# A change to a kernel

A Trainium2 kernel in raw Bass. Each change is traced through the code before it is run; then its result is given, and at the end why.

## The inputs

The reference program's inputs, by name, type and shape:

~~~text
x: float32 [1, 2048, 256]
ctx_768: float32 [1, 1601, 192]
g_xattn: float32 [1]
g_ffn: float32 [1]
L0_xattn_Wq: float32 [256, 256]
L0_xattn_bq: float32 [256]
L0_xattn_Wk: float32 [192, 256]
L0_xattn_bk: float32 [256]
L0_xattn_Wv: float32 [192, 256]
L0_xattn_bv: float32 [256]
L0_xattn_Wo: float32 [256, 256]
L0_xattn_bo: float32 [256]
L0_ffn_router_W: float32 [2, 256, 6]
L0_ffn_router_b: float32 [2, 6]
L0_ffn_gate_bias: float32 [2, 6]
L0_ffn_exp_Wup: float32 [6, 256, 256]
L0_ffn_exp_bup: float32 [6, 256]
L0_ffn_exp_Wg: float32 [6, 256, 256]
L0_ffn_exp_bg: float32 [6, 256]
L0_ffn_exp_Wdown: float32 [6, 256, 256]
L0_ffn_exp_bdown: float32 [6, 256]
L0_ffn_share_Wup: float32 [256, 512]
L0_ffn_share_bup: float32 [512]
L0_ffn_share_Wg: float32 [256, 256]
L0_ffn_share_bg: float32 [256]
L0_ffn_share_Wdown: float32 [256, 256]
L0_ffn_share_bdown: float32 [256]
L0_ffn_norm_w: float32 [2, 256]
~~~

## The kernel

This version passes the check below. Parts that the changes do not touch are left out, as marked.

~~~python
from contextlib import ExitStack
import numpy as np
import concourse.bass as bass
from concourse import mybir
F32 = mybir.dt.float32
F32R = mybir.dt.float32r
ALU = mybir.AluOpType
ACT = mybir.ActivationFunctionType
AX = mybir.AxisListType
P = 128
D = 256
C = D // P
NTOK = 2048
TILES = NTOK // P
GROUP = 512
NG = NTOK // GROUP
TG = GROUP // P
DC = 192
DR = DC - P
A, B, E, A_LO = 0, 1, 2, 3
Y, Y_LO, YB, YE = 0, 1, 2, 3
PASSES = ((A, Y), (A, Y_LO), (A_LO, Y), (B, YB), (E, YE))
ONE_HI, ONE_LO = 64, 96
KEYS = 1601
KPAD = KEYS + 1
KB = (KEYS + P - 1) // P
KROWS = [min(P, KEYS - b * P) for b in range(KB)]
SB = [(0, 512), (512, 1024), (1024, 1536), (1536, KPAD)]
TGRP = [range(0, 4), range(4, 8), range(8, 12), range(12, 13)]
NE = 6
ROUNDS = 2
UNITS = 2 + NE
GROUPS = ROUNDS * NG
SCALE = 1.0 / float(np.sqrt(D // 8))
LN_EPS = 1e-5
RMS_EPS = 1e-6
WQ, WK, WV, WO = 0, C * D, C * D + C * 3 * P, C * D + 2 * C * 3 * P
WA = WO + C * D
NW = 22
WCHUNK = NW * 2 * D // TILES
BQ, BU = 0, 2
BG = BU + 2 * UNITS
BDN = BG + 2 * UNITS
NWC = BDN + 2
NCOL = NWC + 2 * GROUPS
R_RB = 0
R_GB = R_RB + NE * GROUPS
R_G = R_GB + NE * GROUPS
NROW = R_G + 2
W_HI, W_LO, W_HI2 = 0, 32, 64
R_HI = 96
def up_index(k):
    return k if k < 2 else 4 + 3 * (k - 2)
def gate_index(k):
    return 2 if k < 2 else 5 + 3 * (k - 2)
def down_index(k):
    return 3 if k < 2 else 6 + 3 * (k - 2)
def wait(eng, sem, value):
    if isinstance(value, int) and value <= 0:
        return
    eng.wait_ge(sem, value)
def build(nc, x, ctxT, w_att, b_o, w_ffn, cols, rows, w_router, b_down, out):
    with ExitStack() as ctx:
        base = nc.sbuf_base
        place = [(base + 31) // 32 * 32]
        def at(name, shape, dt, offset):
            return nc.alloc_sbuf_tensor_at(name, shape, dt, offset=offset)
        def sb(name, shape, dt=F32):
            size = 4 * int(np.prod(shape[1:]))
            t = at(name, shape, dt, place[0])
            place[0] += (size + 31) // 32 * 32
            return t
        sems = {}
        def sem(name):
            sems[name] = ctx.enter_context(nc.semaphore(name))
            return sems[name]
# ... lines 77 to 101 left out
        yk = sb("yk", [P, 4, KPAD], F32R)
# ... lines 103 to 126 left out
        y_raw = sb("y_raw", [P, 2, KPAD])
# ... lines 128 to 130 left out
        wa_raw = sb("wa_raw", [P, WA])
# ... lines 132 to 169 left out
        ps = ctx.enter_context(nc.psum_tensor("ps", [P, 8, 512], F32))
        ld_cols, ld_rows, ld_small, ld_bo = sem("ld_cols"), sem("ld_rows"), sem("ld_small"), sem("ld_bo")
        ld_wqk, ld_wvo = sem("ld_wqk"), sem("ld_wvo")
# ... lines 173 to 175 left out
        zeroed, const, tg_done, ones_done = sem("zeroed"), sem("const"), sem("tg_done"), sem("ones_done")
        wa_split_hi, wa_split_lo = sem("wa_split_hi"), sem("wa_split_lo")
        y_split_hi, y_split_lo = sem("y_split_hi"), sem("y_split_lo")
        wqk_mm, wqk_act, wqk_dve = sem("wqk_mm"), sem("wqk_act"), sem("wqk_dve")
        zb_mm, zb_dve, bq_hi, bq_lo = sem("zb_mm"), sem("zb_dve"), sem("bq_hi"), sem("bq_lo")
        wvo_mm, wvo_act, wvo_dve, wvo_sum, wvo_e = (sem(n) for n in ("wvo_mm", "wvo_act", "wvo_dve", "wvo_sum", "wvo_e"))
        ye_one, y_ones = sem("ye_one"), sem("y_ones")
        ln_st, ln_ag, ln_var, ln_rs, ln_done = sem("ln_st"), sem("ln_ag"), sem("ln_var"), sem("ln_rs"), sem("ln_done")
        lnT_mm, lnT_act, lnT_dve = sem("lnT_mm"), sem("lnT_act"), sem("lnT_dve")
        z_mm, z_act = sem("z_mm"), sem("z_act")
        v_mm, v_act, v_dve = sem("v_mm"), sem("v_act"), sem("v_dve")
        w_done, wh_act, wh_done = sem("w_done"), sem("wh_act"), sem("wh_done")
        zs_32, zs_hi, zs_lo = sem("zs_32"), sem("zs_hi"), sem("zs_lo")
        s_mm, s_max, s_neg, s_max4, s_exp = sem("s_mm"), sem("s_max"), sem("s_neg"), sem("s_max4"), sem("s_exp")
        t_mm, t_act, t_dve = sem("t_mm"), sem("t_act"), sem("t_dve")
        o_mm, o_inv, o_sc, o_x2, o_keep, o_bn, o_ag, o_var, o_rs, o_n = (sem(n) for n in (
            "o_mm", "o_inv", "o_sc", "o_x2", "o_keep", "o_bn", "o_ag", "o_var", "o_rs", "o_n"))
        n_mm, n_act = sem("n_mm"), sem("n_act")
# ... lines 194 to 204 left out
        def f(ap):
            return ap.bitcast(F32)
        SCORE = [0, 1, 2, 3]
        TBANK = [4, 5]
        OBANK, XBANK = 6, 7
        HB, GB, DB, BB, RB = [0, 1], [2, 3], [4, 5], 6, 7
# ... lines 211 to 214 left out
        V_AFTER = {1: range(0, 7), 2: range(7, KB)}
# ... lines 216 to 223 left out
        def bank_of(*job):
            return jobs.index(job) % 8
        def bank_free(eng, *job):
            before = jobs.index(job) - 8
            if before >= 0:
                kind, *which = jobs[before]
                eng.wait_ge(*freed[kind](*which))
        block = ctx.enter_context(nc.Block())
        @block.sync
        def _(sp):
            xt = x.rearrange("(t p) d -> p t d", p=P)
            def load_x(g):
                sp.dma_start(x2[:, TG * g:TG * g + TG, :], xt[:, TG * g:TG * g + TG, :]).then_inc(ld_x[g], 16)
            load_x(0)
            sp.dma_start(wa_raw[:, 0:WV], w_att[:, 0:WV]).then_inc(ld_wqk, 16)
            sp.dma_start(colp[:], cols).then_inc(ld_cols, 16)
            sp.dma_start(wa_raw[:, WV:WA], w_att[:, WV:WA]).then_inc(ld_wvo, 16)
            sp.dma_start(bo_rows[:], b_o).then_inc(ld_bo, 16)
            load_x(1)
            for b, (lo, hi) in enumerate(SB):
                hi = min(hi, KEYS)
                sp.dma_start(y_raw[:, :, lo:hi], ctxT[:, :, lo:hi]).then_inc(ld_y[b], 16)
            load_x(2)
            load_x(3)
            sp.dma_start(rowp[:], rows.broadcast_to([P, NROW])).then_inc(ld_rows, 16)
            sp.dma_start(wr_raw[:], w_router).then_inc(ld_small, 16)
            sp.wait_ge(zeroed, 1)
            for p0 in (W_HI, W_LO, W_HI2):
                sp.dma_start(bd_raw[p0:p0 + NE, :], b_down).then_inc(ld_small, 16)
            sp.dma_start(stage[:], w_ffn[:, 0:WCHUNK]).then_inc(ld_w, 16)
            with sp.Fori(1, TILES) as m:
                sp.wait_ge(w_done, m)
                sp.dma_start(stage[:], w_ffn[:, bass.ds(m * WCHUNK, WCHUNK)]).then_inc(ld_w, 16)
            ot = out.rearrange("(t p) d -> p t d", p=P)
            for g in range(NG):
                sp.wait_ge(f_dve, TG * (g + 1))
                sp.dma_start(ot[:, TG * g:TG * g + TG, :], x2[:, TG * g:TG * g + TG, :]).then_inc(out_done, 16)
            sp.wait_ge(out_done, 16 * NG)
        @block.gpsimd
        def _(pool):
            nc.gpsimd.memset(bd_raw[:], 0.0).then_inc(zeroed, 1)
            nc.gpsimd.memset(y_raw[:, :, KEYS:KPAD], 0.0).then_inc(zeroed, 1)
            nc.gpsimd.memset(ident[:], 0.0).then_inc(zeroed, 1)
            nc.gpsimd.memset(tri[:], 0.0).then_inc(zeroed, 1)
            nc.gpsimd.memset(wp[:], 0.0).then_inc(zeroed, 1)
            nc.gpsimd.memset(half[:], -0.5).then_inc(const, 1)
            pool.wait_ge(zeroed, 5)
            nc.gpsimd.affine_select(out=ident[:], in_=ident[:], compare_op=ALU.not_equal, fill=1.0,
                                    base=0, pattern=[[-1, P]], channel_multiplier=1).then_inc(const, 1)
            nc.gpsimd.affine_select(out=tri[:], in_=tri[:], compare_op=ALU.is_ge, fill=1.0,
                                    base=0, pattern=[[-1, NE], [1, NE]], channel_multiplier=0).then_inc(const, 1)
            def ln_root(g):
                pool.wait_ge(ln_var, g + 1)
                t = slice(TG * g, TG * g + TG)
                nc.gpsimd.tensor_tensor(rstd[:, t], var[:, t], half[:].broadcast_to([P, TG]), ALU.pow).then_inc(ln_rs, 1)
            pool.wait_ge(const, 2)
            nc.gpsimd.tensor_tensor(ones_col[:], ident[:, ONE_HI:ONE_HI + 1], ident[:, ONE_LO:ONE_LO + 1], ALU.add).then_inc(ye_one, 1)
            ln_root(0)
            pool.wait_ge(ye_one, 1)
            pool.wait_ge(ln_rs, 1)
            nc.gpsimd.tensor_copy(yk[DR:P, YE, :], ones_col[DR:P, :].broadcast_to([DR, KPAD])).then_inc(y_ones, 1)
            pool.wait_ge(y_ones, 1)
            for g in range(1, NG):
                ln_root(g)
            def attention_rstd(t):
                pool.wait_ge(o_var, t + 1)
                nc.gpsimd.tensor_tensor(rstd[:, bass.ds(t, 1)], var[:, bass.ds(t, 1)], half[:], ALU.pow).then_inc(o_rs, 1)
            def split_z(t):
                nc.gpsimd.tensor_copy(z32[:, A:B + 1, :], state[:, :, bass.ds(t * P, P)]).then_inc(zs_32, 1)
                nc.gpsimd.tensor_copy(z32[:, E, :], z_e[:, bass.ds(t * P, P)]).then_inc(zs_32, 1)
                pool.wait_ge(zs_32, 2 * t + 2)
                pool.wait_ge(zs_hi, 2 * t + 2)
                nc.gpsimd.tensor_tensor(zt[:, A_LO, :], z32[:, A, :], f(zt[:, A, :]), ALU.subtract).then_inc(zs_lo, 1)
                pool.wait_ge(zs_lo, 3 * t + 1)
                nc.gpsimd.tensor_tensor(zt[DR:P, B, :], z32[DR:P, B, :], f(zt[DR:P, B, :]), ALU.subtract).then_inc(zs_lo, 1)
                pool.wait_ge(zs_lo, 3 * t + 2)
                row = slice(ONE_LO, ONE_LO + 1)
                nc.gpsimd.tensor_tensor(zt[row, E, :], z32[row, E, :], f(zt[row, E, :]), ALU.subtract).then_inc(zs_lo, 1)
                pool.wait_ge(zs_lo, 3 * t + 3)
            pool.wait_ge(z_act, 3)
            split_z(0)
            pool.wait_ge(ld_small, 64)
            wr = "p u c e -> p (u c e)"
            nc.gpsimd.tensor_copy(wr_hi[:].rearrange(wr), wr_raw[:]).then_inc(wh_done, 1)
            nc.gpsimd.tensor_copy(bd_hi[:], bd_raw[:]).then_inc(wh_done, 1)
            pool.wait_ge(wh_done, 2)
            nc.gpsimd.tensor_tensor(wr_lo[:].rearrange(wr), wr_raw[:], f(wr_hi[:]).rearrange(wr), ALU.subtract).then_inc(const, 1)
            nc.gpsimd.tensor_copy(bd[0:W_HI2, :], f(bd_hi[0:W_HI2, :])).then_inc(const, 1)
            pool.wait_ge(const, 5)
            nc.gpsimd.tensor_tensor(bd[W_HI2:P, :], bd_raw[W_HI2:P, :], f(bd_hi[W_HI2:P, :]), ALU.subtract).then_inc(const, 1)
# ... lines 314 to 322 left out
            def split_input(u):
                lo = (u % NG) * GROUP
                pool.wait_ge(xs_act, u + 1)
                nc.gpsimd.tensor_tensor(xs_lo[:], state[:, :, bass.ds(lo, GROUP)], f(xs_hi[:]),
                                        ALU.subtract).then_inc(xs_pool, 1)
            def norm(u):
                for c in range(C):
                    pool.wait_ge(sqh_act, C * u + c + 1)
                    nc.gpsimd.tensor_tensor(sq_lo[:], sq[:], f(sq_hi[:]), ALU.subtract).then_inc(sq_pool, 1)
                pool.wait_ge(ms_dve, u + 1)
                nc.gpsimd.tensor_tensor(root[:], msum[:], half[:].broadcast_to([P, TG]), ALU.pow).then_inc(ms_pool, 1)
# ... lines 334 to 341 left out
        def _(act):
# ... lines 343 to 348 left out
            def ln_high(g):
                for c in range(C):
                    act.wait_ge(lnT_mm, C * g + c + 1)
                    nc.scalar.copy(ln_hi[:, g % 2, c, :], ps[:, bank_of("T", g, c), :]).then_inc(lnT_act, 1)
            def z_out(g):
                for part in (A, B, E):
                    act.wait_ge(z_mm, 3 * g + part + 1)
                    columns = slice(GROUP * g, GROUP * g + GROUP)
                    nc.scalar.activation(z_e[:, columns] if part == E else state[:, part, columns], ps[:, bank_of("z", g, part), :],
                                         ACT.Identity, bias=zbias[:, part:part + 1]).then_inc(z_act, 1)
            def y_high(b):
                lo, hi = SB[b]
                act.wait_ge(ld_y[b], 16)
                nc.scalar.copy(yk[:, Y, lo:hi], y_raw[:, 0, lo:hi]).then_inc(y_split_hi, 1)
                nc.scalar.copy(yk[:, YB, lo:hi], y_raw[:, 1, lo:hi]).then_inc(y_split_hi, 1)
            def z_high(t):
                wait(act, s_mm, 4 * t)
                wait(act, zs_lo, 3 * t)
                nc.scalar.copy(zt[:, A:B + 1, :], state[:, :, bass.ds(t * P, P)]).then_inc(zs_hi, 1)
                nc.scalar.copy(zt[:, E, :], z_e[:, bass.ds(t * P, P)]).then_inc(zs_hi, 1)
# ... lines 369 to 395 left out
            def exponent(t):
                act.wait_ge(s_neg, t + 1)
                wait(act, t_mm, 4 * t)
                nc.scalar.activation(prob[:, 0:KEYS], ps[:, 0:4, :].rearrange("p b n -> p (b n)")[:, 0:KEYS], ACT.Exp,
                                     bias=negm[:, 0:1], scale=SCALE,
                                     accum_out=rsum[:, bass.ds(t, 1)]).then_inc(s_exp, 1)
            def high_halves(t):
                for i, grp in enumerate(TGRP):
                    act.wait_ge(t_mm, 4 * t + i + 1)
                    n, k0 = len(grp) * P, grp[0] * P
                    rows = KROWS[grp[0]]
                    nc.scalar.copy(pT_hi[0:rows, k0:k0 + n], ps[0:rows, TBANK[i % 2], 0:n]).then_inc(t_act, 1)
            def to_state(t):
                act.wait_ge(n_mm, t + 1)
                nc.scalar.copy(state[:, :, bass.ds(t * P, P)],
                               ps[:, XBANK, 0:D].rearrange("p (c n) -> p c n", c=C)).then_inc(n_act, 1)
            def weights_high(t):
                act.wait_ge(ld_w, 16 * (t + 1))
                nc.scalar.copy(w_hi[:, bass.ds(t * WCHUNK, WCHUNK)], stage[:]).then_inc(wh_act, 1)
            act.wait_ge(v_dve, KB)
            act.wait_ge(z_act, 3 * NG)
            act.wait_ge(const, 6)
            exponent(0)
            z_high(1)
            high_halves(0)
            weights_high(0)
            exponent(1)
            z_high(2)
            with act.Fori(1, TILES - 2) as t:
                high_halves(t)
                to_state(t - 1)
                weights_high(t)
                exponent(t + 1)
                z_high(t + 2)
            high_halves(TILES - 2)
            to_state(TILES - 3)
            weights_high(TILES - 2)
            exponent(TILES - 1)
            high_halves(TILES - 1)
            weights_high(TILES - 1)
            to_state(TILES - 2)
            to_state(TILES - 1)
            def input_high(u):
                wait(act, u_mm, 2 * UNITS * u)
                wait(act, d_mm, (UNITS - 1) * (u - 1))
                nc.scalar.copy(xs_hi[:], state[:, :, bass.ds((u % NG) * GROUP, GROUP)]).then_inc(xs_act, 1)
            def after_up(u, k):
                for c in range(C):
                    n = 2 * UNITS * u + 2 * k + c
                    act.wait_ge(u_mm, n + 1)
                    wait(act, a_mul, n + 1 - 4)
                    wait(act, g_mm, 2 * UNITS * u + 2 * (k - 2) + 2)
                    bias = colp[:, BU + 2 * k + c:BU + 2 * k + c + 1]
                    nc.scalar.activation(h32[:, k % 2, c, :], ps[:, HB[c], :], ACT.Identity, bias=bias).then_inc(u_act, 1)
                    nc.scalar.activation(h_hi[:, k % 2, c, :], ps[:, HB[c], :], ACT.Identity, bias=bias).then_inc(u_act, 1)
            def after_gate(u, k):
                for c in range(C):
                    n = 2 * UNITS * u + 2 * k + c
                    act.wait_ge(g_mm, n + 1)
                    wait(act, a_mul, n + 1 - 2)
                    nc.scalar.activation(sg[:, c, :], ps[:, GB[c], :], ACT.Silu,
                                         bias=colp[:, BG + 2 * k + c:BG + 2 * k + c + 1]).then_inc(g_act, 1)
            def square(u, c):
                act.wait_ge(y_dve, C * u + c + 1)
                if c:
                    act.wait_ge(ss_mm, C * u + c)
                nc.scalar.activation(sq[:], state[:, c, bass.ds((u % NG) * GROUP, GROUP)], ACT.Square).then_inc(sq_act, 1)
                act.wait_ge(sq_act, C * u + c + 1)
                nc.scalar.copy(sq_hi[:], sq[:]).then_inc(sqh_act, 1)
            def root_transposed(u):
                act.wait_ge(rT_mm, u + 1)
                nc.scalar.copy(rT[:], ps[:, RB, :]).then_inc(rT_act, 1)
            def group(u, first=False, last=False):
                for k in range(UNITS):
                    if k < UNITS - 1:
                        after_up(u, k + 1)
                    elif not last:
                        after_up(u + 1, 0)
                    after_gate(u, k)
                    if k == 0:
                        act.wait_ge(r_tanh, 2 * u + 1)
                        nc.scalar.activation(rt_w[:], rt_w[:], ACT.Tanh, scale=0.5).then_inc(r_tanh, 1)
                    if k == 1:
                        act.wait_ge(wT_mm, u + 1)
                        wait(act, d_mm, 7 * u)
                        nc.scalar.copy(wT[:], ps[:, RB, :]).then_inc(wT_act, 1)
                    if k in (1, 2) and not first:
                        square(u - 1, k - 1)
                    if k == 6 and not first:
                        root_transposed(u - 1)
                    if k == UNITS - 2 and not last:
                        input_high(u + 1)
            act.wait_ge(o_mm, TILES)
            act.wait_ge(n_mm, TILES)
            act.wait_ge(w_done, TILES)
            input_high(0)
            after_up(0, 0)
            group(0, first=True)
            with act.Fori(1, GROUPS - 1) as u:
                group(u)
            group(GROUPS - 1, last=True)
            for c in range(C):
                square(GROUPS - 1, c)
            root_transposed(GROUPS - 1)
        @block.vector
        def _(dve):
# ... lines 502 to 509 left out
            def weights_low_att(parts):
                for n, part in parts:
                    dve.wait_ge(wa_split_hi, n + 1)
                    nc.vector.tensor_tensor(wa_lo[:, part], wa_raw[:, part], f(wa_hi[:, part]), ALU.subtract).then_inc(wa_split_lo, 1)
            weights_low_att(((0, slice(WQ, WK)), (1, slice(WK, WV))))
            def stats(g):
                dve.wait_ge(ld_x[g], 16)
                for t in range(TG * g, TG * g + TG):
                    nc.vector.bn_stats(bn6[:, t, :], x2[:, t, :]).then_inc(ln_st, 1)
                dve.wait_ge(ln_st, TG * (g + 1))
                for t in range(TG * g, TG * g + TG):
                    nc.vector.bn_aggr(mv[:, t, :], bn6[:, t, :]).then_inc(ln_ag, 1)
                dve.wait_ge(ln_ag, TG * (g + 1))
                nc.vector.tensor_scalar(var[:, TG * g:TG * g + TG], mv[:, TG * g:TG * g + TG, 1], LN_EPS, None,
                                        ALU.add).then_inc(ln_var, 1)
            def normalize(g):
                dve.wait_ge(ln_rs, g + 1)
                wait(dve, lnT_mm, C * g)
                for i in range(TG):
                    t = TG * g + i
                    nc.vector.tensor_scalar(ln_xn[:, i, :], x2[:, t, :], mv[:, t, 0:1], rstd[:, t:t + 1],
                                            ALU.subtract, ALU.mult).then_inc(ln_done, 1)
            def ln_low(g):
                for c in range(C):
                    dve.wait_ge(lnT_act, C * g + c + 1)
                    nc.vector.tensor_tensor(ln_lo[:, g % 2, c, :], ps[:, bank_of("T", g, c), :], f(ln_hi[:, g % 2, c, :]),
                                            ALU.subtract).then_inc(lnT_dve, 1)
            dve.wait_ge(ld_cols, 16)
            bq = colp[:, BQ:BQ + C].unsqueeze(2)
            nc.vector.tensor_copy(bq2[:, :, 0:1], bq).then_inc(bq_hi, 1)
            dve.wait_ge(bq_hi, 1)
            nc.vector.tensor_tensor(bq2[:, :, 1:2], bq, f(bq2[:, :, 0:1]), ALU.subtract).then_inc(bq_lo, 1)
            stats(0)
            for m in range(C):
                dve.wait_ge(wqk_act, m + 1)
                nc.vector.tensor_tensor(wqk_lo[:, m, :], ps[:, bank_of("wqk", m), 0:3 * P], f(wqk_hi[:, m, :]),
                                        ALU.subtract).then_inc(wqk_dve, 1)
            normalize(0)
            dve.wait_ge(zb_mm, 1)
# ... lines 549 to 552 left out
            ln_low(0)
            def y_low(b):
                lo, hi = SB[b]
                dve.wait_ge(y_split_hi, 2 * b + 1)
                nc.vector.tensor_tensor(yk[:, Y_LO, lo:hi], y_raw[:, 0, lo:hi], f(yk[:, Y, lo:hi]),
                                        ALU.subtract).then_inc(y_split_lo, 1)
                dve.wait_ge(y_split_hi, 2 * b + 2)
                nc.vector.tensor_tensor(yk[0:DR, YE, lo:hi], y_raw[0:DR, 1, lo:hi], f(yk[0:DR, YB, lo:hi]),
                                        ALU.subtract).then_inc(y_split_lo, 1)
            normalize(1)
            y_low(0)
            dve.wait_ge(wvo_act, 1)
            nc.vector.tensor_tensor(wvo[:, A_LO, :], ps[:, bank_of("wvo", A), 0:D], f(wvo[:, A, :]), ALU.subtract).then_inc(wvo_dve, 1)
            dve.wait_ge(wvo_act, 2)
            nc.vector.tensor_tensor(wvo[DR:P, B, :], ps[DR:P, bank_of("wvo", B), 0:D], f(wvo[DR:P, B, :]),
                                    ALU.subtract).then_inc(wvo_dve, 1)
            dve.wait_ge(wvo_mm, 3)
            dve.wait_ge(ld_bo, 16)
            nc.vector.tensor_tensor(vo[:], ps[:, bank_of("wvo", E), 0:D], bo_rows[:], ALU.add).then_inc(wvo_sum, 1)
            dve.wait_ge(wvo_sum, 1)
            nc.vector.tensor_copy(wvo[:, E, :], vo[:]).then_inc(wvo_e, 1)
            dve.wait_ge(wvo_e, 1)
            row = slice(ONE_LO, ONE_LO + 1)
            nc.vector.tensor_tensor(wvo[row, E, :], vo[row, :], f(wvo[row, E, :]), ALU.subtract).then_inc(wvo_dve, 1)
            ln_low(1)
            for b in range(1, len(SB)):
                y_low(b)
            stats(2)
            normalize(2)
            stats(3)
            for g in range(1, NG):
                if g > 1:
                    for b in V_AFTER.get(g - 1, ()):
                        r = KROWS[b]
                        dve.wait_ge(v_act, b + 1)
                        nc.vector.tensor_tensor(v_lo[0:r, b, :], ps[0:r, bank_of("V", b), 0:D], f(v_hi[0:r, b, :]),
                                                ALU.subtract).then_inc(v_dve, 1)
                if g + 1 < NG:
                    ln_low(g + 1)
                if g + 2 < NG:
                    normalize(g + 2)
            def weights_low(t):
                part = bass.ds(t * WCHUNK, WCHUNK)
                dve.wait_ge(wh_act, t + 1)
                nc.vector.tensor_tensor(w_lo[:, part], stage[:], f(w_hi[:, part]), ALU.subtract).then_inc(w_done, 1)
            def bank_max(t, b):
                lo, hi = SB[b]
                dve.wait_ge(s_mm, 4 * t + b + 1)
                nc.vector.tensor_reduce(bmax[:, b:b + 1], ps[:, SCORE[b], 0:min(hi, KEYS) - lo], AX.X,
                                        ALU.max).then_inc(s_max, 1)
            def neg_max(t):
                dve.wait_ge(s_max, 4 * t + 4)
                nc.vector.tensor_reduce(bmax[:, 0:1], bmax[:, 0:4], AX.X, ALU.max).then_inc(s_max4, 1)
                dve.wait_ge(s_max4, t + 1)
                nc.vector.tensor_scalar(negm[:], bmax[:, 0:1], -SCALE, None, ALU.mult).then_inc(s_neg, 1)
            def low_half(t, i):
                grp = TGRP[i]
                n, k0, rows = len(grp) * P, grp[0] * P, KROWS[grp[0]]
                dve.wait_ge(t_act, 4 * t + i + 1)
                nc.vector.tensor_tensor(pT_lo[0:rows, k0:k0 + n], ps[0:rows, TBANK[i % 2], 0:n],
                                        f(pT_hi[0:rows, k0:k0 + n]), ALU.subtract).then_inc(t_dve, 1)
            def residual(t):
                one = bass.ds(t, 1)
                dve.wait_ge(s_exp, t + 1)
                nc.vector.reciprocal(rinv[:, one], rsum[:, one]).then_inc(o_inv, 1)
                dve.wait_ge(o_inv, t + 1)
                nc.vector.tensor_tensor(rinv[:, one], rinv[:, one], tanh_g[:, 0:1], ALU.mult).then_inc(o_sc, 1)
                dve.wait_ge(o_sc, t + 1)
                dve.wait_ge(o_mm, t + 1)
                row = x2[:, one, :].rearrange("p a n -> p (a n)")
                nc.vector.scalar_tensor_tensor(out=o_row[:], in0=ps[:, OBANK, 0:D], scalar=rinv[:, one], in1=row,
                                               op0=ALU.mult, op1=ALU.add).then_inc(o_x2, 1)
                dve.wait_ge(o_x2, t + 1)
                nc.vector.bn_stats(bn6[:, 0, :], o_row[:]).then_inc(o_bn, 1)
                dve.wait_ge(o_bn, t + 1)
                nc.vector.tensor_scalar(row, o_row[:], 1.0, None, ALU.mult).then_inc(o_keep, 1)
                nc.vector.bn_aggr(mv[:, 0, :], bn6[:, 0, :]).then_inc(o_ag, 1)
                dve.wait_ge(o_ag, t + 1)
                nc.vector.tensor_scalar(var[:, one], mv[:, 0, 1:2], LN_EPS, None, ALU.add).then_inc(o_var, 1)
            def normed(t):
                one = bass.ds(t, 1)
                dve.wait_ge(o_rs, t + 1)
                nc.vector.tensor_scalar(o_row[:], o_row[:], mv[:, 0, 0:1],
                                        rstd[:, one], ALU.subtract, ALU.mult).then_inc(o_n, 1)
            dve.wait_ge(tg_done, 2)
            for b in range(4):
                bank_max(0, b)
            neg_max(0)
            def attention_tile(t, first=False, last=False):
                low_half(t, 0)
                if not first:
                    residual(t - 1)
                low_half(t, 1)
                if not last:
                    bank_max(t + 1, 0)
                low_half(t, 2)
                if not first:
                    normed(t - 1)
                low_half(t, 3)
                if not last:
                    for b in range(1, 4):
                        bank_max(t + 1, b)
                    neg_max(t + 1)
                weights_low(t)
            attention_tile(0, first=True)
            with dve.Fori(1, TILES - 1) as t:
                attention_tile(t)
            attention_tile(TILES - 1, last=True)
            residual(TILES - 1)
            normed(TILES - 1)
            def h_low(u, k):
                for c in range(C):
                    n = 2 * UNITS * u + 2 * k + c
                    dve.wait_ge(u_act, 2 * n + 2)
                    nc.vector.tensor_tensor(h_lo[:, k % 2, c, :], h32[:, k % 2, c, :], f(h_hi[:, k % 2, c, :]),
                                            ALU.subtract).then_inc(u_dve, 1)
            def activated(u, k):
                for c in range(C):
# ... lines 671 to 689 left out
            CHAIN = 12
            def route_a(u):
                step = [0]
                def link(instruction):
                    step[0] += 1
                    instruction.then_inc(r_chain, 1)
                    dve.wait_ge(r_chain, CHAIN * u + step[0])
                def per_tile(row):
                    return rowp[:, bass.ds(row + u * NE, NE)].unsqueeze(1).broadcast_to([P, TG, NE])
# ... lines 699 to 716 left out
            def route_b(u):
                dve.wait_ge(r_tanh, 2 * u + 2)
                nc.vector.tensor_scalar(rt_w[:], rt_w[:], 0.5, 0.5, ALU.mult, ALU.add).then_inc(r_chain, 1)
                dve.wait_ge(r_chain, CHAIN * u + CHAIN - 1)
                nc.vector.tensor_tensor(rt_w[:], rt_w[:], rt_c[:], ALU.mult).then_inc(r_chain, 1)
                dve.wait_ge(r_chain, CHAIN * u + CHAIN)
                nc.vector.tensor_copy(rt_h[:], rt_w[:]).then_inc(r_dve, 1)
                dve.wait_ge(r_dve, 2 * u + 2)
                nc.vector.tensor_copy(wp[:, :, W_HI:W_HI + NE], f(rt_h[:])).then_inc(r_ready, 1)
                nc.vector.tensor_copy(wp[:, :, W_HI2:W_HI2 + NE], f(rt_h[:])).then_inc(r_ready, 1)
                nc.vector.tensor_tensor(wp[:, :, W_LO:W_LO + NE], rt_w[:], f(rt_h[:]), ALU.subtract).then_inc(r_ready, 1)
            def group_columns(u):
                return bass.ds((u % NG) * GROUP, GROUP)
            def y_out(u):
                dve.wait_ge(d_mm, (UNITS - 1) * (u + 1))
                for c in range(C):
                    s = state[:, c, group_columns(u)]
                    nc.vector.scalar_tensor_tensor(out=s, in0=ps[:, DB[c], :], scalar=bdn2[:, c:c + 1], in1=s,
                                                   op0=ALU.add, op1=ALU.add).then_inc(y_dve, 1)
            def mean_square(u):
                dve.wait_ge(ss_mm, C * u + C)
                nc.vector.tensor_reduce(msum[:], ps[:, RB, 0:2 * TG * C].rearrange("p (c i n) -> p n i c", c=C, n=2)[:, 0, :, :],
                                        AX.X, ALU.add).then_inc(ms_sum, 1)
                dve.wait_ge(ms_sum, u + 1)
                nc.vector.tensor_scalar(msum[:], msum[:], 1.0 / D, RMS_EPS, ALU.mult, ALU.add).then_inc(ms_dve, 1)
            def root_halves(u):
                dve.wait_ge(ms_pool, u + 1)
                nc.vector.tensor_copy(root_h[:], root[:]).then_inc(rh_dve, 1)
                dve.wait_ge(rh_dve, u + 1)
                nc.vector.tensor_copy(wp[:, :, R_HI:R_HI + 1], f(root_h[:]).unsqueeze(2)).then_inc(rr_dve, 1)
                nc.vector.tensor_tensor(wp[:, :, R_HI + 1:R_HI + 2], root[:].unsqueeze(2), f(root_h[:]).unsqueeze(2),
                                        ALU.subtract).then_inc(rr_dve, 1)
            def rms(u):
                dve.wait_ge(rb_mm, u + 1)
                for c in range(C):
                    s = state[:, c, group_columns(u)]
                    nc.vector.scalar_tensor_tensor(out=s, in0=s, scalar=colp[:, bass.ds(NWC + c + u * C, 1)],
                                                   in1=ps[:, RB, :], op0=ALU.mult, op1=ALU.mult).then_inc(y_norm, 1)
            def group(u, first=False, last=False):
                for k in range(UNITS):
                    if k == 0:
                        route_a(u)
                    if k == UNITS - 1 and not first:
                        rms(u - 1)
                    if k < UNITS - 1:
                        h_low(u, k + 1)
                    elif not last:
                        h_low(u + 1, 0)
                    if k == 4 and not first:
                        mean_square(u - 1)
                    if k == 5 and not first:
                        root_halves(u - 1)
                    activated(u, k)
                    if k == 0:
                        route_b(u)
                        if not first:
                            y_out(u - 1)
            dve.wait_ge(o_mm, TILES)
            dve.wait_ge(w_done, TILES)
            dve.wait_ge(n_mm, TILES)
            h_low(0, 0)
            group(0, first=True)
            with dve.Fori(1, GROUPS - 1) as u:
                group(u)
            group(GROUPS - 1, last=True)
            y_out(GROUPS - 1)
# ... lines 783 to 790 left out
        def _(pe):
            def product(dst, terms):
                last = None
                n = 3 * len(terms)
                i = 0
                for wh, wl, xh, xl in terms:
                    for w, v in ((wh, xh), (wh, xl), (wl, xh)):
                        last = nc.tensor.matmul(dst, w, v, start=(i == 0), stop=(i == n - 1))
                        i += 1
                return last
            def halves(start, n):
                return wa_hi[:, start:start + n], wa_lo[:, start:start + n]
# ... lines 803 to 814 left out
            def x_transposes(g):
                pe.wait_ge(ln_done, TG * (g + 1))
                for c in range(C):
                    bank_free(pe, "T", g, c)
                    for i in range(TG):
                        m = nc.tensor.transpose(ps[:, bank_of("T", g, c), i * P:i * P + P], ln_xn[:, i, c * P:c * P + P], ident[:])
                    m.then_inc(lnT_mm, 1)
            x_transposes(0)
            pe.wait_ge(wa_split_lo, 4)
            for part in (A, B, E):
                bank_free(pe, "wvo", part)
                product(ps[:, bank_of("wvo", part), 0:D],
                        [halves(WV + c * 3 * P + part * P, P) + halves(WO + c * D, D) for c in range(C)]).then_inc(wvo_mm, 1)
            x_transposes(1)
            pe.wait_ge(wqk_dve, C)
            for g in range(NG):
# ... lines 831 to 833 left out
                    columns = slice(part * P, part * P + P)
                    product(ps[:, bank_of("z", g, part), :],
                            [(wqk_hi[:, c, columns], wqk_lo[:, c, columns], ln_hi[:, g % 2, c, :], ln_lo[:, g % 2, c, :])
                             for c in range(C)]).then_inc(z_mm, 1)
                for b in V_AFTER.get(g, ()):
                    if b == 0:
                        pe.wait_ge(y_split_lo, 2 * len(SB))
                        pe.wait_ge(y_ones, 1)
                        pe.wait_ge(wvo_dve, 3)
                    r = KROWS[b]
                    bank_free(pe, "V", b)
                    for n, (left, right) in enumerate(PASSES):
                        m = nc.tensor.matmul(ps[0:r, bank_of("V", b), 0:D], yk[:, right, b * P:b * P + r], wvo[:, left, :],
                                             start=(n == 0), stop=(n == len(PASSES) - 1))
                    m.then_inc(v_mm, 1)
                if g + 2 < NG:
                    x_transposes(g + 2)
            def scores(t, b):
                lo, hi = SB[b]
                if b == 0:
                    pe.wait_ge(zs_lo, 3 * (t + 1))
                    wait(pe, s_exp, t)
                for n, (left, right) in enumerate(PASSES):
                    m = nc.tensor.matmul(ps[:, SCORE[b], 0:hi - lo], zt[:, left, :], yk[:, right, lo:hi],
                                         start=(n == 0), stop=(n == len(PASSES) - 1))
                m.then_inc(s_mm, 1)
            def transposes(t, i):
                if i == 0:
                    pe.wait_ge(s_exp, t + 1)
                wait(pe, t_dve, 4 * t + i - 1)
                for n, kb in enumerate(TGRP[i]):
                    r = KROWS[kb]
                    m = nc.tensor.transpose(ps[0:r, TBANK[i % 2], n * P:n * P + P], prob[:, kb * P:kb * P + r], ident[:])
                m.then_inc(t_mm, 1)
            def values(t):
                wait(pe, o_x2, t)
                for i, grp in enumerate(TGRP):
                    pe.wait_ge(t_dve, 4 * t + i + 1)
                    for kb in grp:
                        r = KROWS[kb]
                        ph, pl = pT_hi[0:r, kb * P:kb * P + P], pT_lo[0:r, kb * P:kb * P + P]
                        for n, (p, v) in enumerate(((ph, v_hi), (ph, v_lo), (pl, v_hi))):
                            m = nc.tensor.matmul(ps[:, OBANK, 0:D], p, v[0:r, kb, :], start=(kb == 0 and n == 0),
                                                 stop=(kb == KB - 1 and n == 2))
                m.then_inc(o_mm, 1)
            def normed_transposes(t):
                pe.wait_ge(o_n, t + 1)
                for c in range(C):
                    m = nc.tensor.transpose(ps[:, XBANK, c * P:c * P + P], o_row[:, c * P:c * P + P], ident[:])
                m.then_inc(n_mm, 1)
            def attention_tile(t, first=False, last=False):
                transposes(t, 0)
                transposes(t, 1)
                if not last:
                    scores(t + 1, 0)
                transposes(t, 2)
                if not last:
                    scores(t + 1, 1)
                transposes(t, 3)
                if not last:
                    scores(t + 1, 2)
                if not first:
                    normed_transposes(t - 1)
                if not last:
                    scores(t + 1, 3)
                values(t)
            pe.wait_ge(v_dve, KB)
            pe.wait_ge(z_act, 3 * NG)
            for b in range(4):
                scores(0, b)
            attention_tile(0, first=True)
            with pe.Fori(1, TILES - 1) as t:
                attention_tile(t)
            attention_tile(TILES - 1, last=True)
            pe.wait_ge(n_act, TILES - 1)
            normed_transposes(TILES - 1)
            def w(m, c, e):
                start = (m * C + c) * D + e * P
                return w_hi[:, start:start + P], w_lo[:, start:start + P]
            def up(u, k):
                if k == 0:
                    pe.wait_ge(xs_pool, u + 1)
                for e in range(C):
                    n = 2 * UNITS * u + 2 * k + e
                    wait(pe, u_act, 2 * (n - 1))
                    product(ps[:, HB[e], :], [w(up_index(k), c, e) + (xs_hi[:, c, :], xs_lo[:, c, :])
                                              for c in range(C)]).then_inc(u_mm, 1)
            def gate(u, k):
                pe.wait_ge(u_dve, 2 * UNITS * u + 2 * k + 2)
                for e in range(C):
                    n = 2 * UNITS * u + 2 * k + e
                    wait(pe, g_act, n - 1)
                    product(ps[:, GB[e], :], [w(gate_index(k), c, e) + (h_hi[:, k % 2, c, :], h_lo[:, k % 2, c, :])
                                              for c in range(C)]).then_inc(g_mm, 1)
            def down(u, k):
                pe.wait_ge(a_split_lo, 2 * (UNITS - 1) * u + 2 * k)
                if k == 1:
                    wait(pe, y_dve, C * u)
                for e in range(C):
                    i = 0
# ... lines 934 to 941 left out
            def down_biases(u):
                pe.wait_ge(wT_act, u + 1)
                for e in range(C):
                    nc.tensor.matmul(ps[:, DB[e], :], bd[:, e * P:e * P + P], wT[:], start=False, stop=False)
            def expert_weights(u, k):
                pe.wait_ge(wT_act, u + 1)
                wait(pe, a_fin, 2 * (UNITS - 1) * u + 2 * (k - 1))
                nc.tensor.matmul(ps[:, BB, :], pick[:, k - 2, :], wT[:], start=True, stop=True).then_inc(b_mm, 1)
            def router_weights(u):
                pe.wait_ge(r_ready, 3 * u + 3)
                for i in range(TG):
                    m = nc.tensor.transpose(ps[:, RB, i * P:i * P + P], wp[:, i, :], ident[:])
                m.then_inc(wT_mm, 1)
            def squares(u, c):
                pe.wait_ge(sq_pool, C * u + c + 1)
                for i in range(TG):
                    col = 2 * (c * TG + i)
                    nc.tensor.matmul(ps[:, RB, col:col + 2], sq_hi[:, i * P:i * P + P], ones2[:], start=True, stop=False)
                    m = nc.tensor.matmul(ps[:, RB, col:col + 2], sq_lo[:, i * P:i * P + P], ones2[:], start=False, stop=True)
                m.then_inc(ss_mm, 1)
            def root_transposes(u):
                pe.wait_ge(rr_dve, 2 * u + 2)
                for i in range(TG):
                    m = nc.tensor.transpose(ps[:, RB, i * P:i * P + P], wp[:, i, :], ident[:])
                m.then_inc(rT_mm, 1)
            def root_broadcast(u):
                pe.wait_ge(rT_act, u + 1)
                nc.tensor.matmul(ps[:, RB, :], pick[:, NE, :], rT[:], start=True, stop=True).then_inc(rb_mm, 1)
            def group(u, first=False, last=False):
                for k in range(UNITS):
                    if k < UNITS - 1:
                        up(u, k + 1)
                    elif not last:
                        up(u + 1, 0)
                        router_gates(u + 1)
                    gate(u, k)
                    if k >= 2:
                        expert_weights(u, k)
                        down(u, k - 1)
                    if k == 0 and not first:
                        down(u - 1, UNITS - 1)
                    if k == 1:
                        router_weights(u)
                    if k == 2:
                        down_biases(u)
                        if not first:
                            squares(u - 1, 0)
                    if k == 3 and not first:
                        squares(u - 1, 1)
                    if k == 5 and not first:
                        root_transposes(u - 1)
                    if k == 6 and not first:
                        root_broadcast(u - 1)
            def router_gates(u):
                wait(pe, y_norm, C * (u - 1))
                for i in range(TG):
                    n = 0
                    for c in range(C):
                        xh, xl = xs_hi[:, c, i * P:i * P + P], xs_lo[:, c, i * P:i * P + P]
                        rh = wr_hi[:, bass.ds(u, 1), c, :].rearrange("p a e -> p (a e)")
                        rl = wr_lo[:, bass.ds(u, 1), c, :].rearrange("p a e -> p (a e)")
                        for a, b in ((xh, rh), (xh, rl), (xl, rh)):
                            m = nc.tensor.matmul(ps[:, RB, i * P:i * P + NE], a, b, start=(n == 0), stop=(n == 5))
                            n += 1
                m.then_inc(r_mm, 1)
            pe.wait_ge(w_done, TILES)
            pe.wait_ge(n_act, TILES)
            up(0, 0)
            router_gates(0)
            pe.wait_ge(ones_done, 2 + NE)
            group(0, first=True)
            with pe.Fori(1, GROUPS - 1) as u:
                group(u)
            group(GROUPS - 1, last=True)
# ... lines 1016 to 1021 left out
            for t in range(TILES):
                g = t // TG
                pe.wait_ge(y_norm, C * (NG + g + 1))
                wait(pe, f_dve, t - 7)
                for c in range(C):
                    m = nc.tensor.transpose(ps[:, t % 8, c * P:c * P + P], state[:, c, t * P:t * P + P], ident[:])
                m.then_inc(f_mm, 1)
def kernel(**inputs):
# ... lines 1030 to 1032 left out
    def rows_by_partition(w, p):
        k = w.shape[0] // p
        return w.reshape(k, p, w.shape[1]).transpose(1, 0, 2).reshape(p, k * w.shape[1])
    def columns(v):
        return v.reshape(-1, C, P).transpose(2, 0, 1).reshape(P, -1)
    y = a["ctx_768"][0].T
    ctxT = np.stack([y[:P], np.concatenate([y[P:], y[P:]])], axis=1)
    def parts(w, bias):
        e = np.zeros((D, P), w.dtype)
        e[:, :DR], e[:, ONE_HI], e[:, ONE_LO] = w[:, P:], bias, bias
        return np.concatenate([w[:, :P], w[:, P:], w[:, P:], e], axis=1)
    w_att = np.concatenate([rows_by_partition(w, P) for w in (
        a["L0_xattn_Wq"].T, parts(a["L0_xattn_Wk"].T, a["L0_xattn_bk"]), parts(a["L0_xattn_Wv"].T, a["L0_xattn_bv"]),
        a["L0_xattn_Wo"])], axis=1)
# ... lines 1047 to 1064 left out
    args = [nc.dram_tensor(k, v.shape, mybir.dt.from_np(v.dtype), kind="ExternalInput").ap() for k, v in arrays.items()]
    o = nc.dram_tensor("out", (NTOK, D), F32, kind="ExternalOutput").ap()
# ... lines 1067 to 1070 left out
~~~

## The check

Each version is built for the chip and then run in the instruction-level simulator with its race detector on. The run must end, and the outputs must be finite and agree with the reference within bounds. A version can fail by a data race, a semaphore race, a deadlock, NaN or inf, wrong values, a read of memory that it has not written, or a refusal by the build. The simulator fills memory that was never written with NaN and refuses most reads of bytes that still belong to an earlier tile. The race detector takes semaphore waits and drains, with what follows from them, as order. Queue order serves between TensorE's matmuls and transposes, except in the row-tile case below; on another engine it does not order a compute instruction's write after an earlier compute instruction's read, whatever the distance. It also counts as data races, when nothing orders them, two engines on one PSUM bank and 32-partition quadrant, reads included; two matmuls from different row tiles of one tiling mode into one bank and quadrant; and two Pool instructions in which different Q7 cores both read or both write the same 16 partitions, the cores being counted from each operand's start partition. A wait on an engine's compute instruction covers its earlier compute instructions. Most reads of SBUF or PSUM bytes last written under another tensor's name are refused, padding included.

## Change 1, to the kernel above

~~~diff
--- before.py
+++ after.py
@@ -179,7 +179,7 @@
         wqk_mm, wqk_act, wqk_dve = sem("wqk_mm"), sem("wqk_act"), sem("wqk_dve")
         zb_mm, zb_dve, bq_hi, bq_lo = sem("zb_mm"), sem("zb_dve"), sem("bq_hi"), sem("bq_lo")
         wvo_mm, wvo_act, wvo_dve, wvo_sum, wvo_e = (sem(n) for n in ("wvo_mm", "wvo_act", "wvo_dve", "wvo_sum", "wvo_e"))
-        ye_one, y_ones = sem("ye_one"), sem("y_ones")
+        ye_low, ye_one, y_ones = sem("ye_low"), sem("ye_one"), sem("y_ones")
         ln_st, ln_ag, ln_var, ln_rs, ln_done = sem("ln_st"), sem("ln_ag"), sem("ln_var"), sem("ln_rs"), sem("ln_done")
         lnT_mm, lnT_act, lnT_dve = sem("lnT_mm"), sem("lnT_act"), sem("lnT_dve")
         z_mm, z_act = sem("z_mm"), sem("z_act")
@@ -234,8 +234,8 @@
             xt = x.rearrange("(t p) d -> p t d", p=P)
             def load_x(g):
                 sp.dma_start(x2[:, TG * g:TG * g + TG, :], xt[:, TG * g:TG * g + TG, :]).then_inc(ld_x[g], 16)
+            sp.dma_start(wa_raw[:, 0:WV], w_att[:, 0:WV]).then_inc(ld_wqk, 16)
             load_x(0)
-            sp.dma_start(wa_raw[:, 0:WV], w_att[:, 0:WV]).then_inc(ld_wqk, 16)
             sp.dma_start(colp[:], cols).then_inc(ld_cols, 16)
             sp.dma_start(wa_raw[:, WV:WA], w_att[:, WV:WA]).then_inc(ld_wvo, 16)
             sp.dma_start(bo_rows[:], b_o).then_inc(ld_bo, 16)
@@ -285,6 +285,14 @@
             pool.wait_ge(y_ones, 1)
             for g in range(1, NG):
                 ln_root(g)
+                if g == 1:
+                    pool.wait_ge(ln_rs, 2)
+                    for b, (lo, hi) in enumerate(SB):
+                        pool.wait_ge(y_split_hi, 2 * b + 2)
+                        wait(pool, ye_low, b)
+                        nc.gpsimd.tensor_tensor(yk[0:DR, YE, lo:hi], y_raw[0:DR, 1, lo:hi], f(yk[0:DR, YB, lo:hi]),
+                                                ALU.subtract).then_inc(ye_low, 1)
+                    pool.wait_ge(ye_low, len(SB))
             def attention_rstd(t):
                 pool.wait_ge(o_var, t + 1)
                 nc.gpsimd.tensor_tensor(rstd[:, bass.ds(t, 1)], var[:, bass.ds(t, 1)], half[:], ALU.pow).then_inc(o_rs, 1)
@@ -419,22 +427,21 @@
             z_high(1)
             high_halves(0)
             weights_high(0)
+            z_high(2)
             exponent(1)
-            z_high(2)
             with act.Fori(1, TILES - 2) as t:
                 high_halves(t)
+                weights_high(t)
+                z_high(t + 2)
+                exponent(t + 1)
                 to_state(t - 1)
-                weights_high(t)
-                exponent(t + 1)
-                z_high(t + 2)
             high_halves(TILES - 2)
-            to_state(TILES - 3)
             weights_high(TILES - 2)
             exponent(TILES - 1)
+            to_state(TILES - 3)
             high_halves(TILES - 1)
             weights_high(TILES - 1)
             to_state(TILES - 2)
-            to_state(TILES - 1)
             def input_high(u):
                 wait(act, u_mm, 2 * UNITS * u)
                 wait(act, d_mm, (UNITS - 1) * (u - 1))
@@ -467,6 +474,8 @@
                 nc.scalar.copy(rT[:], ps[:, RB, :]).then_inc(rT_act, 1)
             def group(u, first=False, last=False):
                 for k in range(UNITS):
+                    if k == UNITS - 2 and not last:
+                        input_high(u + 1)
                     if k < UNITS - 1:
                         after_up(u, k + 1)
                     elif not last:
@@ -483,12 +492,10 @@
                         square(u - 1, k - 1)
                     if k == 6 and not first:
                         root_transposed(u - 1)
-                    if k == UNITS - 2 and not last:
-                        input_high(u + 1)
             act.wait_ge(o_mm, TILES)
-            act.wait_ge(n_mm, TILES)
             act.wait_ge(w_done, TILES)
             input_high(0)
+            to_state(TILES - 1)
             after_up(0, 0)
             group(0, first=True)
             with act.Fori(1, GROUPS - 1) as u:
@@ -556,9 +563,6 @@
                 dve.wait_ge(y_split_hi, 2 * b + 1)
                 nc.vector.tensor_tensor(yk[:, Y_LO, lo:hi], y_raw[:, 0, lo:hi], f(yk[:, Y, lo:hi]),
                                         ALU.subtract).then_inc(y_split_lo, 1)
-                dve.wait_ge(y_split_hi, 2 * b + 2)
-                nc.vector.tensor_tensor(yk[0:DR, YE, lo:hi], y_raw[0:DR, 1, lo:hi], f(yk[0:DR, YB, lo:hi]),
-                                        ALU.subtract).then_inc(y_split_lo, 1)
             normalize(1)
             y_low(0)
             dve.wait_ge(wvo_act, 1)
@@ -575,10 +579,10 @@
             row = slice(ONE_LO, ONE_LO + 1)
             nc.vector.tensor_tensor(wvo[row, E, :], vo[row, :], f(wvo[row, E, :]), ALU.subtract).then_inc(wvo_dve, 1)
             ln_low(1)
+            stats(2)
+            normalize(2)
             for b in range(1, len(SB)):
                 y_low(b)
-            stats(2)
-            normalize(2)
             stats(3)
             for g in range(1, NG):
                 if g > 1:
@@ -619,6 +623,7 @@
                 nc.vector.tensor_tensor(rinv[:, one], rinv[:, one], tanh_g[:, 0:1], ALU.mult).then_inc(o_sc, 1)
                 dve.wait_ge(o_sc, t + 1)
                 dve.wait_ge(o_mm, t + 1)
+                wait(dve, n_mm, t)
                 row = x2[:, one, :].rearrange("p a n -> p (a n)")
                 nc.vector.scalar_tensor_tensor(out=o_row[:], in0=ps[:, OBANK, 0:D], scalar=rinv[:, one], in1=row,
                                                op0=ALU.mult, op1=ALU.add).then_inc(o_x2, 1)
@@ -640,19 +645,19 @@
             neg_max(0)
             def attention_tile(t, first=False, last=False):
                 low_half(t, 0)
-                if not first:
-                    residual(t - 1)
                 low_half(t, 1)
                 if not last:
                     bank_max(t + 1, 0)
                 low_half(t, 2)
                 if not first:
-                    normed(t - 1)
+                    residual(t - 1)
                 low_half(t, 3)
                 if not last:
                     for b in range(1, 4):
                         bank_max(t + 1, b)
                     neg_max(t + 1)
+                if not first:
+                    normed(t - 1)
                 weights_low(t)
             attention_tile(0, first=True)
             with dve.Fori(1, TILES - 1) as t:
@@ -773,7 +778,6 @@
                             y_out(u - 1)
             dve.wait_ge(o_mm, TILES)
             dve.wait_ge(w_done, TILES)
-            dve.wait_ge(n_mm, TILES)
             h_low(0, 0)
             group(0, first=True)
             with dve.Fori(1, GROUPS - 1) as u:
@@ -837,7 +841,8 @@
                              for c in range(C)]).then_inc(z_mm, 1)
                 for b in V_AFTER.get(g, ()):
                     if b == 0:
-                        pe.wait_ge(y_split_lo, 2 * len(SB))
+                        pe.wait_ge(y_split_lo, len(SB))
+                        pe.wait_ge(ye_low, len(SB))
                         pe.wait_ge(y_ones, 1)
                         pe.wait_ge(wvo_dve, 3)
                     r = KROWS[b]
@@ -892,11 +897,10 @@
                 transposes(t, 3)
                 if not last:
                     scores(t + 1, 2)
+                    scores(t + 1, 3)
+                values(t)
                 if not first:
                     normed_transposes(t - 1)
-                if not last:
-                    scores(t + 1, 3)
-                values(t)
             pe.wait_ge(v_dve, KB)
             pe.wait_ge(z_act, 3 * NG)
             for b in range(4):
@@ -905,8 +909,6 @@
             with pe.Fori(1, TILES - 1) as t:
                 attention_tile(t)
             attention_tile(TILES - 1, last=True)
-            pe.wait_ge(n_act, TILES - 1)
-            normed_transposes(TILES - 1)
             def w(m, c, e):
                 start = (m * C + c) * D + e * P
                 return w_hi[:, start:start + P], w_lo[:, start:start + P]
@@ -1005,8 +1007,10 @@
                             n += 1
                 m.then_inc(r_mm, 1)
             pe.wait_ge(w_done, TILES)
+            up(0, 0)
+            pe.wait_ge(n_act, TILES - 1)
+            normed_transposes(TILES - 1)
             pe.wait_ge(n_act, TILES)
-            up(0, 0)
             router_gates(0)
             pe.wait_ge(ones_done, 2 + NE)
             group(0, first=True)
~~~

### Trace

1. Hunks in order.
- Semaphore `ye_low` is added.
- SP swaps the first `wa_raw` load with `load_x(0)`.
- Pool gains four subtracts into `yk[0:DR, YE, lo:hi]` after `ln_root(1)`.
- ACT attention: `weights_high` and `z_high(t + 2)` go before `exponent(t + 1)`, and `to_state(t - 1)` after it. `to_state(15)` leaves the tail.
- ACT FFN: `input_high(u + 1)` goes to the head of k=6. The `n_mm` 16 wait goes, and `to_state(15)` follows `input_high(0)`.
- DVE: `y_low` loses the YE half; `stats(2)` and `normalize(2)` go before `y_low(1..3)`; `residual` gains `wait(dve, n_mm, t)`; `residual` and `normed` move later; a second `n_mm` 16 wait goes.
- PE: V waits for `y_split_lo` 4 and `ye_low` 4; `normed_transposes(t - 1)` goes after `values(t)`; `up(0, 0)` goes before `normed_transposes(15)`.

2. SP swap. The two loads have separate destinations and semaphores (`ld_wqk`, `ld_x[0]`), each used once. Closed.

3. Pool block, data. Operands are SBUF only, with 64 partitions starting at 0. `y_split_hi >= 2b + 2` means that ACT wrote YB for chunk b, and ACT had waited `ld_y[b]`, so `y_raw` and `yk[YB]` are both ordered. Column 1601 of `y_raw` is Pool's own memset, covered by `pool.wait_ge(zeroed, 5)`. Does the earlier copy into `yk[DR:P, YE]`, starting at partition 64, clash by core? `pool.wait_ge(y_ones, 1)` precedes. The four subtracts are chained by `wait(pool, ye_low, b)`, with `ln_rs` 2 in front and `ye_low` 4 behind. No two run unordered.

4. Counts. `y_low` now increments `y_split_lo` once per chunk, 4 in all, and PE waits for `len(SB)` = 4. `ye_low` also reaches 4. Both halves of YE are awaited before V, through `ye_low` and `y_ones`; the scores follow on the same engine.

5. Could the Pool block hang the prologue? `ln_root(2)` now follows `y_split_hi` 8, and DVE's `normalize(2)` waits `ln_rs` 3. That needs ACT to reach `y_high(3)`, whose place is left out. In the passing version DVE consumed all `y_split_hi` in `y_low(1..3)` before `normalize(2)`, so no `y_high` can sit behind work that needs `normalize(2)`. Only PE's V waits on `y_split_lo`, and V comes after z of group 1, which needs `ln_low(1)`, still earlier on DVE. No cycle.

6. ACT attention order, t=1. `high_halves(1)`, `weights_high(1)`, then `z_high(3)`, which waits `s_mm` 12, that is `scores(2, 3)`. PE tile 1 issues `scores(2, 3)` after `transposes(1, 3)`, which waits `t_dve` 6: low halves 0 and 1 of tile 1. They need only `high_halves(1)`. `normed_transposes(0)` no longer stands before those scores. `weights_high(1)` needs `ld_w` 32, hence `w_done` 1 from DVE tile 0. The prologue's `z_high(2)` before `exponent(1)` needs `s_mm` 8 from PE tile 0, likewise free.

7. DVE tile t. `low_half(t, 2)` needs `transposes(t, 2)`, behind `scores(t + 1, 0)`. `residual(t - 1)` comes next and needs `o_mm` t (`values(t - 1)`) and `n_mm` t-1 (`normed_transposes(t - 2)`, end of PE tile t-1): both earlier. `low_half(t, 3)` then feeds `values(t)`, whose `o_x2` t is satisfied. `normed(t - 1)` follows `neg_max(t + 1)`, and `normed_transposes(t - 1)` follows `values(t)`. First trip t=1: `residual(0)` waits `n_mm` >= 0, true at once. Last: `residual(15)` waits `n_mm` 15, from PE tile 15.

8. One dependency runs through Pool's attention loop, left out: scores of t+1 now precede `residual(t - 1)` on DVE, so `split_z(t + 1)` must not be queued behind `attention_rstd(t - 1)`. The printed lines do not decide it; this stays a risk.

9. Is `o_row` overwritten while PE transposes it? `residual(t)` waits `n_mm` t, so transposes 0..t-1 have completed; their `o_n` wait also covers the `mv[:, 0]` read by `normed(t - 1)`. For `o_keep`'s read of `o_row`, `o_var` comes later on DVE, and `o_rs` carries it to `normed`. Ordered.

10. Bank 7: `normed_transposes(t)` against ACT's read in `to_state(t - 1)`. PE issues the former after `values(t + 1)`, whose `t_dve` 4(t+1)+4 implies `t_act` for `high_halves(t + 1)`. ACT issues `to_state(t - 1)` in trip t, before `high_halves(t + 1)`, and a wait covers earlier ones. Tile 15: `high_halves(15)` follows `to_state(13)`, and the transpose there is tile 14. For tile 15's transpose, `n_act` 15 is awaited. The Trainium skill's rule to guard PSUM by bank and quadrant is met.

11. Bank 6: `values(t)` waits `o_x2` t. `pT_hi`: `high_halves(t + 1)` waits `t_mm` issued after `values(t)`. `negm`, `bmax` and the score banks still go through `s_exp`.

12. Without `n_mm` 16, is `input_high(0)` ordered after ACT's own `to_state(0..3)`? The Trainium skill grants no same-engine read-after-write from queue order. `o_mm` 16 implies `high_halves(15)` completed, which lies after `to_state(13)`, so columns 0 to 511 are covered. Aliases of `xs_hi` are set in omitted lines.

13. Handover. `input_high(0)` releases `split_input(0)`, then `up(0, 0)`, which writes banks 0 and 1; PE saw `s_exp` 16, and DVE's maxima precede that. Then `n_act` 15 and `o_n` 16 allow `normed_transposes(15)`. ACT's `to_state(15)` waits only for that, gives `n_act` 16, and frees `router_gates(0)` into bank 7. DVE's dropped wait is recovered: `h_low(0, 0)` waits `u_act`, issued after `to_state(15)`.

14. `input_high(u + 1)` at the head of k=6 waits `u_mm` 16(u+1), so `up(u, 7)` must finish without `after_up(u, 7)`. For e=1, n = 16u+15 waits `u_act` 2(16u+14), met by `after_up(u, 6)`, issued at k=5. Before it PE runs `root_transposes(u - 1)` and `down(u, 4)`, fed by earlier ACT work (`activated` is left out). `xs_hi` readers: all `up` and `router_gates(u)` precede that `u_mm`; Pool's `split_input(u)` precedes through `xs_pool`. For u+1=4 the state of group 0 needs `rms(0)`: `d_mm` 21 lies behind `router_gates(3)`, which waits `y_norm` 4. Ordered.

15. Weighing: no printed line yields a fault. The riskiest new access is the reuse of `o_row`, closed by `wait(dve, n_mm, t)`; next is bank 7, closed by `pe.wait_ge(t_dve, 4 * t + i + 1)`. Among what remains open is Pool's hidden loop order, which could only hang. A pass is forecast.

Verdict before the run: it passes the check (chance of passing: 72 in 100).

### Result

The version passed the check.

## Why change 1 passed

A near version failed with a data race:

~~~text
RaceCondition: Single-core race (core 0)
WRITE(o_row_80) without proper synchronization with prior op READ(o_row_80) which is PE instruction #1392, but this WRITE is only synchronized with PE instructions through #1391.
Prior Instruction I-2928 :  PE Matmult wait:S[o_n]>=15 out=[dt.float32@ps_set+3584:[[4096, 128], [1, 128]]] in=[dt.float32@ident_51_set:[[128, 128], [1, 128]], dt.float32@o_row_80_set:[[256, 128], [1, 128]]] start_tensor_calc=True stop_tensor_calc=True is_transpose=True tile_size=(128, 128) tile_position=(0, 0) 
[cut]
~~~

From that version to this one:

~~~diff
--- before.py
+++ after.py
@@ -624,4 +624,5 @@
                 dve.wait_ge(o_sc, t + 1)
                 dve.wait_ge(o_mm, t + 1)
+                wait(dve, n_mm, t)
                 row = x2[:, one, :].rearrange("p a n -> p (a n)")
                 nc.vector.scalar_tensor_tensor(out=o_row[:], in0=ps[:, OBANK, 0:D], scalar=rinv[:, one], in1=row,
~~~

The likeliest break was the reuse of `o_row`. In the passing kernel PE issued `normed_transposes(t - 1)` before `values(t)`, so `dve.wait_ge(o_mm, t + 1)` in `residual(t)` also covered the transposes' reads. The change puts the transposes after `values(t)`; that wait no longer reaches them, and `wait(dve, n_mm, t)` does.

The near version lacks only that line. Its message names a write of `o_row_80` against PE #1392, a transpose waiting `o_n` >= 15, ordered only through #1391. That transpose is in `normed_transposes(14)`; the output offset 3584 = 7 × 512 is the start of bank 7. #1391 is likely the last matmul of `values(15)`, and the write likely the `scalar_tensor_tensor` of `residual(15)`.

Inside the loop another chain helps. `residual(t - 1)` follows `low_half(t, 2)`, whose `t_act` rests on `t_mm` of transposes issued after `normed_transposes(t - 2)`. `residual(15)`, after the loop, has no such chain, which fits the 15 in the message.

The rule is the check's: a wait on an engine's compute instruction covers its earlier compute instructions, not later ones. The message shows it. The Trainium skill's big-picture page calls unsynchronised concurrent access to the same memory a real hazard; the chip was not run.

The trace in hindsight. The forecast was right. Step 9 decided it: `residual(t)` waits `n_mm` t, so transposes 0 to t-1 have read `o_row`; step 7's "`residual(15)` waits `n_mm` 15" gives the case the near run broke. Step 9 left unsaid that the old `o_mm` wait had covered this. Step 8 rested on Pool's left-out attention loop, step 5 on the left-out place of `y_high(3)`, step 12 on left-out aliases of `xs_hi`, and step 14 on the left-out `activated`. The pass settles in the simulator that Pool's order does not hang and that the prologue has no cycle.

To carry over. When an engine's reads of a shared buffer are moved behind the instruction whose semaphore guarded the buffer's next write, check that the writer waits on the moved reads' own semaphore or on another that covers them, and test the iteration peeled off after the loop, where incidental waits are missing.
